# A change to a kernel

A Trainium2 kernel in raw Bass. Each change is traced through the code before it is run; then its result is given, and at the end why.

## The inputs

The reference program's inputs, by name, type and shape:

~~~text
x: float32 [8, 112, 512]
ctx_1024: float32 [8, 375, 256]
L0_attn_wq: float32 [512, 512]
L0_attn_wk: float32 [512, 512]
L0_attn_wv: float32 [512, 512]
L0_attn_wo: float32 [512, 512]
L0_xattn_Wq: float32 [512, 2048]
L0_xattn_Wk: float32 [256, 2048]
L0_xattn_Wv: float32 [256, 2048]
L0_xattn_Wo: float32 [2048, 512]
L0_xattn_gq: float32 [128]
L0_xattn_gk: float32 [128]
L0_ffn_gate_w: float32 [8, 512]
L0_ffn_gate_bias: float32 [8]
L0_ffn_shared_gw: float32 [1408, 512]
L0_ffn_shared_dw: float32 [512, 704]
L0_ffn_up_w: float32 [8, 704, 512]
L0_ffn_down_w: float32 [8, 512, 352]
~~~

## The kernel

This version passes the check below. Parts that the changes do not touch are left out, as marked.

~~~python
from contextlib import ExitStack
import concourse.bass as bass
from concourse import mybir
F32 = mybir.dt.float32
F32R = mybir.dt.float32r
U32 = mybir.dt.uint32
ALU = mybir.AluOpType
ACT = mybir.ActivationFunctionType
AX_X = mybir.AxisListType.X
P = 128
BANK = 512
B, T, D = 8, 112, 512
TOK = B * T
DC = D // P
HALF = B // 2
# ... lines 16 to 21 left out
QUADS = SA_HEADS // QUAD
SA_SCALE = float(SA_DH) ** -0.5
XA_HEADS, XA_DH = 16, 128
KV, CD = 375, 256
CC = CD // P
KT_N = 3
KT = KV // KT_N
KVP = KV + 1
PAIRS = XA_HEADS // 2
PW = 2 * XA_DH
# ... lines 32 to 37 left out
TILES = TOK // P
UNIT_W = DC * 2 * HID + HC * D
# ... lines 40 to 42 left out
def hold(eng, sem, i, per, n):
    if isinstance(i, int) and i * per + n <= 0:
        return
    eng.wait_ge(sem, i * per + n)
# ... lines 47 to 54 left out
def round_high(pool, hi, raw, zero):
    zeros = zero[0:raw.shape[0], 0:1]
    if len(raw.shape) == 3:
        zeros = zeros.unsqueeze(2)
    return pool.tensor_tensor(hi, raw, zeros.broadcast_to(list(raw.shape)), ALU.add)
def three_products(pe, out, st_hi, st_lo, mv_hi, mv_lo, first, last):
    pe.matmul(out, st_hi, mv_hi, start=first, stop=False)
    pe.matmul(out, st_lo, mv_hi, start=False, stop=False)
    return pe.matmul(out, st_hi, mv_lo, start=False, stop=last)
def layer_norm_stages(env, sem, x, rows, tiles, groups=1):
# ... lines 65 to 85 left out
def turn_stages(nc, env, sem, norm_done, banks):
    resid, hi, lo, ident = env["resid"], env["xT_hi"], env["xT_lo"], env["ident"]
# ... lines 88 to 98 left out
    def low(dve, b):
        dve.wait_ge(sem["turn_hi"], b + 1)
        dve.tensor_tensor(lo[:, :, b * T:(b + 1) * T], views[b % 2], hi[:, :, b * T:(b + 1) * T].bitcast(F32),
                          ALU.subtract).then_inc(sem["turn_lo"], 1)
# ... lines 103 to 109 stand in the diff
    ctx_hi, ctx_lo = env["ctx_hi"], env["ctx_lo"]
    ln_stat = layer_norm_stages(env, env["self_norm"], resid, T, B)[0]
    with ExitStack() as es:
        def sb(name, shape, dt=F32):
            return es.enter_context(nc.sbuf_tensor("sa_" + name, shape, dt))
        def ps(name, shape):
            return es.enter_context(nc.psum_tensor("sa_" + name, shape, F32))
        xT_raw = sb("xT_raw", [P, DC, TOK])
        ctx_raw = sb("ctx_raw", [P, CC, B // 2 * KV])
        wv_raw = sb("wv_raw", [P, DC, D])
        wv_hi, wv_lo = sb("wv_hi", [P, DC, D], F32R), sb("wv_lo", [P, DC, D], F32R)
        w_raw = sb("w_raw", [P, 3, D])
        w_hi, w_lo = sb("w_hi", [P, 3, D], F32R), sb("w_lo", [P, 3, D], F32R)
        V = sb("V", [P, B, D])
# ... lines 124 to 127 left out
        probsT = sb("probsT", [P, 2, QUAD * T])
        o_nat = sb("o_nat", [P, 2, P])
        oT_hi, oT_lo = sb("oT_hi", [P, 2, T], F32R), sb("oT_lo", [P, 2, T], F32R)
# ... lines 131 to 134 left out
        o_ps = ps("o_ps", [P, BANK])
        y_ps = ps("y_ps", [P, BANK])
        proj_ps = ps("proj_ps", [P, BANK])
# ... lines 138 to 144 stand in the diff
        def split_qk_hi(pool, i, q):
            hold(pool, sem["qk_loaded"], i, 16, 16 * (q + 1))
            hold(pool, sem["proj_ready"], i, 4, 4 * q)
            round_high(pool, w_hi[:, 0:2, :], w_raw[:, 0:2, :], env["zero"]).then_inc(sem["qk_hi_done"], 1)
        def split_wo_hi(pool, i, q):
# ... lines 150 to 155 stand in the diff
                return None
            return 4 * (s // B) + p
        @block.sync
        def _(sp):
# ... lines 160 to 162 left out
            sp.dma_start(w_raw[:, 0:2, :], w_quads[0, :, 0:2, :]).then_inc(sem["qk_loaded"], 16)
            sp.dma_start(w_raw[:, 2, :], w_quads[0, :, 2, :]).then_inc(sem["wo_loaded"], 16)
            sp.dma_start(resid[0:T, :, :], x).then_inc(sem["x_loaded"], 16)
# ... lines 166 to 176 stand in the diff
            pool.memset(mask[:], 0.0).then_inc(sem["consts_set"], 1)
            pool.memset(env["neg_half"][:], -0.5).then_inc(sem["consts_set"], 1)
            pool.memset(env["ones"][:], 1.0).then_inc(sem["consts_set"], 1)
            pool.memset(env["zero"][:], 0.0).then_inc(sem["consts_set"], 1)
# ... lines 181 to 187 left out
            for half in range(2):
                cols = slice(half * (B // 2) * KV, (half + 1) * (B // 2) * KV)
                pool.wait_ge(sem["ctx_loaded"], 16 * (half + 1))
                round_high(pool, ctx_hi[:, :, cols], ctx_raw[:], env["zero"]).then_inc(sem["ctx_hi_done"], 1)
                pool.wait_ge(sem["ctx_hi_done"], half + 1)
                pool.tensor_tensor(ctx_lo[:, :, cols], ctx_raw[:], ctx_hi[:, :, cols].bitcast(F32),
                                   ALU.subtract).then_inc(sem["ctx_lo_done"], 1)
            def slot(s, i):
                if s % B == 5 and s // B + 1 < QUADS:
# ... lines 197 to 202 stand in the diff
            for c in range(DC):
                act.wait_ge(sem[f"wv_{c}_loaded"], 16)
                act.copy(wv_hi[:, c, :], wv_raw[:, c, :]).then_inc(sem["wv_hi_done"], 1)
# ... lines 206 to 208 left out
                act.wait_ge(sem["v_ready"], b + 1)
                act.copy(V[0:T, b, :], scores_ps[0:T, b % QUAD, :]).then_inc(sem["v_copied"], 1)
# ... lines 211 to 220 left out
                    hold(act, sem["oT_ready"], i, B, u + 1)
                    hold(act, sem["y_ready"], i, B, u - 1)
                    act.copy(oT_hi[:, u % 2, :], o_ps[:, 0:T]).then_inc(sem["oT_hi_done"], 1)
                u = s - 2
                if 0 <= u < N:
                    hold(act, sem["probsT_ready"], i, B, u + 1)
                    hold(act, sem["o_ready"], i, B, u - 1)
# ... lines 228 to 234 left out
                    hold(act, sem["probsT_ready"], i, B, u - 3)
# ... lines 236 to 245 left out
                                  ALU.subtract).then_inc(sem["wv_lo_done"], 1)
                dve.wait_ge(sem["xT_hi_done"], c + 1)
                dve.tensor_tensor(xT_lo[:, c, :], xT_raw[:, c, :], xT_hi[:, c, :].bitcast(F32),
                                  ALU.subtract).then_inc(sem["xT_lo_done"], 1)
# ... lines 250 to 264 left out
                    hold(dve, sem["oT_hi_done"], i, B, u + 1)
                    dve.tensor_tensor(oT_lo[:, u % 2, :], o_ps[:, 0:T], oT_hi[:, u % 2, :].bitcast(F32),
                                      ALU.subtract).then_inc(sem["oT_lo_done"], 1)
# ... lines 268 to 288 left out
                    hold(dve, sem["o_ready"], i, B, u + 1)
                    hold(dve, sem["inv_ready"], i, B, u + 1)
                    hold(dve, sem["oT_ready"], i, B, u - 1)
# ... lines 292 to 294 left out
                                      ALU.mult).then_inc(sem["o_scaled"], 1)
                u = s - 4
                if u >= 0:
                    hold(dve, sem["y_ready"], i, B, u + 1)
                    hold(dve, sem["y_added"], i, B, u)
                    dve.tensor_tensor(resid[0:T, u % B, :], resid[0:T, u % B, :], y_ps[0:T, :],
                                      ALU.add).then_inc(sem["y_added"], 1)
# ... lines 302 to 304 left out
                        dve.wait_ge(sem["y_added"], u + 1)
# ... lines 306 to 308 left out
        def _(pe):
            for start in range(0, B, QUAD):
                for c in range(DC):
                    pe.wait_ge(sem["wv_lo_done"], c + 1)
                    pe.wait_ge(sem["xT_lo_done"], c + 1)
                    for b in range(start, start + QUAD):
                        if start and c == 0:
                            pe.wait_ge(sem["v_copied"], b - QUAD + 1)
# ... lines 317 to 320 left out
                            mm.then_inc(sem["v_ready"], 1)
            def project(i, p):
                hold(pe, sem["qk_lo_done"], i, 1, p // 4 + 1)
                hold(pe, sem["proj_copied"], i, 4, p)
                g = p // 2 % 2
                for c in range(DC):
                    w = slice(c * P, (c + 1) * P)
                    mm = three_products(pe, proj_ps[:, 0:HT], w_hi[:, p % 2, w], w_lo[:, p % 2, w],
                                        xT_hi[:, c, g * HT:(g + 1) * HT], xT_lo[:, c, g * HT:(g + 1) * HT],
                                        c == 0, c == DC - 1)
                mm.then_inc(sem["proj_ready"], 1)
            project(0, 0)
            project(0, 1)
            pe.wait_ge(sem["v_copied"], B)
            pe.wait_ge(sem["consts_set"], 7)
            def slot(s, i):
                u = s - 4
                if u >= 0:
                    hold(pe, sem["o_scaled"], i, B, u + 1)
                    pe.transpose(o_ps[:, 0:T], o_nat[0:T, u % 2, :], ident[0:T, 0:T]).then_inc(sem["oT_ready"], 1)
# ... lines 341 to 355 left out
                    mm.then_inc(sem["probsT_ready"], 1)
# ... lines 357 to 362 left out
                    hold(pe, sem["oT_lo_done"], i, B, u)
# ... lines 364 to 367 left out
                    mm.then_inc(sem["o_ready"], 1)
                u = s - 4
                if u >= 0:
                    hold(pe, sem["wo_lo_done"], i, 1, u // B + 1)
                    hold(pe, sem["oT_lo_done"], i, B, u + 1)
                    hold(pe, sem["y_added"], i, B, u)
                    three_products(pe, y_ps[0:T, :], oT_hi[:, u % 2, :], oT_lo[:, u % 2, :], w_hi[:, 2, :], w_lo[:, 2, :],
# ... lines 375 to 382 stand in the diff
    ln_power, ln_apply = layer_norm_stages(env, env["self_norm"], resid, T, B)[1:]
    next_stat = layer_norm_stages(env, env["cross_norm"], resid, T, B)[0]
    with ExitStack() as es:
        def sb(name, shape, dt=F32):
            return es.enter_context(nc.sbuf_tensor("xa_" + name, shape, dt))
        def ps(name, shape):
            return es.enter_context(nc.psum_tensor("xa_" + name, shape, F32))
        wq_raw, wk_raw, wv_raw, wo_raw = (sb("wq_raw", [P, DC, PW]), sb("wk_raw", [P, CC, PW]),
                                          sb("wv_raw", [P, CC, PW]), sb("wo_raw", [P, 2, D]))
        wq_hi, wq_lo = sb("wq_hi", [P, DC, PW], F32R), sb("wq_lo", [P, DC, PW], F32R)
        wk_hi, wk_lo = sb("wk_hi", [P, CC, PW], F32R), sb("wk_lo", [P, CC, PW], F32R)
        wv_hi, wv_lo = sb("wv_hi", [P, CC, PW], F32R), sb("wv_lo", [P, CC, PW], F32R)
        wo_hi, wo_lo = sb("wo_hi", [P, 2, D], F32R), sb("wo_lo", [P, 2, D], F32R)
# ... lines 396 to 398 left out
        q_ms, q_scale = sb("q_ms", [P, 2, 2, HALF]), sb("q_scale", [P, 2, 2, HALF])
        k_sq, k_hat = sb("k_sq", [P, KT_N * PW]), sb("k_hat", [P, KT_N * PW])
# ... lines 401 to 424 stand in the diff
        def split_hi(pool, i, q, name, raw, hi, done, per, count):
            hold(pool, sem[name + "_loaded"], i, 16, 16 * (q + 1))
            hold(pool, sem[done], i, per, count)
            round_high(pool, hi[:], raw[:], env["zero"]).then_inc(sem[name + "_hi_done"], 1)
        def split_lo(dve, i, q, name, raw, hi, lo):
# ... lines 430 to 444 stand in the diff
                     (wq_raw, "wq", slice(0, 4 * PW)), (wo_raw, "wo", slice(8 * PW, 12 * PW)))
            for raw, name, cols in loads:
# ... lines 447 to 458 stand in the diff
            pool.memset(kT_lo[:, :, KV:KVP].bitcast(F32), 0.0).then_inc(sem["pads_set"], 1)
# ... lines 460 to 466 stand in the diff
                               ALU.mult).then_inc(sem["gain_ready"], 1)
            def query_scale(i, k):
                g = k % 2
                hold(pool, sem["qms_done"], i, 2, k + 1)
                hold(pool, sem["exp_done"], i, 2 * B, B * (k - 1))
# ... lines 472 to 479 stand in the diff
                    pool.tensor_tensor(k_ms[0:KT, :], k_ss[0:KT, :], sum_eps[0:KT, :], ALU.add).then_inc(sem["kms_done"], 1)
                    hold(pool, sem["kms_done"], i, B, u + 1)
# ... lines 482 to 488 stand in the diff
                    q = s // B + 1
                    split_hi(pool, i, q, "wk", wk_raw, wk_hi, "k_ready", 2 * B, 2 * B * q)
                u = s - 1
                if 0 <= u < N:
                    hold(pool, sem["inv_done"], i, B, u + 1)
# ... lines 494 to 501 stand in the diff
                if s == 0:
# ... lines 503 to 505 left out
        def _(act):
            def queries_out(i, p):
                g, h = p // 2 % 2, p % 2
                hold(act, sem["q_ready"], i, 4, p + 1)
                act.activation(qT_hi[:, h, g * HT:(g + 1) * HT], y_ps[:, 0:HT], ACT.Copy,
                               scale=gain[:, 0:1]).then_inc(sem["q_hi_done"], 1)
                if h == 0:
# ... lines 513 to 539 stand in the diff
                    hold(act, sem["probsT_ready"], i, B, u - 1)
                    for h in range(2):
                        act.activation(probs[0:T, u % 2, h, :], scores_ps[0:T, h, 0:KV], ACT.Exp,
# ... lines 543 to 557 stand in the diff
                if s == 0:
# ... lines 559 to 563 left out
            run_slots(act, slot, HEAD, LAG, PAIRS)
        @block.vector
# ... lines 566 to 572 stand in the diff
                hold(dve, sem["q_sq_done"], i, 4, p + 1)
                dve.scalar_tensor_tensor(out=qT_lo[:, h, cols], in0=y_ps[:, 0:HT], scalar=gain[:, 0:1],
                                         in1=qT_hi[:, h, cols].bitcast(F32), op0=ALU.mult,
                                         op1=ALU.subtract).then_inc(sem["q_lo_done"], 1)
            def mean_squares(i, k):
                hold(dve, sem["qss_ready"], i, 2, k + 1)
                hold(dve, sem["q_scale_done"], i, 2, k - 1)
# ... lines 580 to 599 stand in the diff
                    dve.tensor_tensor(resid[0:T, u % B, :], resid[0:T, u % B, :], y_ps[0:T, :],
                                      ALU.add).then_inc(sem["y_added"], 1)
                    if u >= N - B:
                        dve.wait_ge(sem["y_added"], u + 1)
# ... lines 604 to 619 stand in the diff
                    hold(dve, sem["bias_ready"], i, B, u)
                    dve.tensor_reduce(row_max[0:T, u % 2, :], scores_ps[0:T, :, 0:KV], AX_X, ALU.max).then_inc(sem["max_done"], 1)
# ... lines 622 to 624 left out
                    dve.scalar_tensor_tensor(out=bias[0:T, u % 2, :], in0=row_max[0:T, u % 2, :], scalar=-1.0,
                                             in1=q_scale[0:T, u % B // HALF, :, u % HALF], op0=ALU.mult,
# ... lines 627 to 651 stand in the diff
                k = squares_after(s)
                if k is not None:
# ... lines 654 to 664 left out
        def _(pe):
            def project(out, u, tile, w_hi, w_lo):
                cols = slice(u % B * KV + tile * KT, u % B * KV + (tile + 1) * KT)
                for c in range(CC):
                    mm = three_products(pe, out, ctx_hi[:, c, cols], ctx_lo[:, c, cols], w_hi[:, c, :], w_lo[:, c, :],
                                        c == 0, c == CC - 1)
                return mm
            def queries(i, p):
                g, h = p // 2 % 2, p % 2
                hold(pe, sem["wq_lo_done"], i, 1, p // 4 + 1)
                hold(pe, sem["q_lo_done"], i, 4, p)
                for c in range(DC):
                    w = slice(h * XA_DH, (h + 1) * XA_DH)
                    mm = three_products(pe, y_ps[:, 0:HT], wq_hi[:, c, w], wq_lo[:, c, w],
                                        xT_hi[:, c, g * HT:(g + 1) * HT], xT_lo[:, c, g * HT:(g + 1) * HT],
                                        c == 0, c == DC - 1)
                mm.then_inc(sem["q_ready"], 1)
            def sum_squares(i, k):
                hold(pe, sem["q_sq_done"], i, 4, 2 * k + 2)
                hold(pe, sem["q_lo_done"], i, 4, 2 * k + 2)
                for h in range(2):
                    for b in range(HALF):
                        at = h * HALF + b
# ... lines 688 to 693 stand in the diff
                    hold(pe, sem["wk_lo_done"], i, 1, u // B + 1)
# ... lines 695 to 725 stand in the diff
                    hold(pe, sem["q_lo_done"], i, 4, 4 * (u // B) + 2 * (u % B // HALF) + 2)
                    hold(pe, sem["exp_done"], i, 2 * B, 2 * u)
                    cols = slice(u % B * T, (u % B + 1) * T)
# ... lines 729 to 733 left out
                if 0 <= u < N:
                    hold(pe, sem["probs_done"], i, B, u + 1)
# ... lines 736 to 767 stand in the diff
                        turn(pe, b)
                    pe.wait_ge(sem["turn_lo"], B)
                    queries(0, 0)
# ... lines 771 to 777 stand in the diff
                if k is not None:
# ... lines 779 to 781 left out
def experts(nc, env, gateT, gate_bias, w_units, sorted_x, sorted_y, out):
# ... lines 783 to 786 left out
    RING = 3
    with ExitStack() as es:
        def sb(name, shape, dt=F32):
            return es.enter_context(nc.sbuf_tensor("ex_" + name, shape, dt))
        def ps(name, shape):
            return es.enter_context(nc.psum_tensor("ex_" + name, shape, F32))
        rows = sb("rows", [P, TILES, D])
        raw = sb("raw", [P, RING, UNIT_W])
# ... lines 795 to 806 left out
        before, every = sb("before", [P, P]), sb("every", [P, P])
# ... lines 808 to 819 left out
        y_ps = ps("y_ps", [P, 2, BANK])
        turn_ps = ps("turn_ps", [P, 2, BANK])
# ... lines 822 to 828 left out
        sem = {n: es.enter_context(nc.semaphore("ex_" + n)) for n in names + LN_SEMS + TURN_SEMS}
# ... lines 830 to 853 left out
                    sp.wait_ge(sem["y_ready"], downs_before(u - RING + 1))
# ... lines 855 to 902 left out
            round_high(pool, gate_hi[:], gate_w[:], env["zero"]).then_inc(sem["gate_hi_done"], 1)
# ... lines 904 to 932 left out
                    pool.wait_ge(sem["y_ready"], TILES)
                round_high(pool, h_hi[0:m, c, cols], h_full[0:m, k % 2, :], env["zero"]).then_inc(sem["h_hi_done"], 1)
# ... lines 935 to 981 left out
                    act.wait_ge(sem["y_ready"], TILES)
# ... lines 983 to 1094 left out
                dve.wait_ge(sem["y_ready"], n + 1)
# ... lines 1096 to 1103 left out
                dve.wait_ge(sem["y_ready"], n + 1)
# ... lines 1105 to 1158 left out
        def _(pe):
# ... lines 1160 to 1213 left out
                mm.then_inc(sem["y_ready"], 1)
# ... lines 1215 to 1248 left out
                mm.then_inc(sem["y_ready"], 1)
# ... lines 1250 to 1274 left out
            for k in range(1, UPS):
# ... lines 1276 to 1284 stand in the diff
        env = {
            "resid": sb("resid", [P, B, D]),
            "xT_hi": sb("xT_hi", [P, DC, TOK], F32R),
            "xT_lo": sb("xT_lo", [P, DC, TOK], F32R),
            "ident": sb("ident", [P, P]),
            "neg_half": sb("neg_half", [P, 8]),
            "ones": sb("ones", [P, 2]),
            "zero": sb("zero", [P, 1]),
            "ln_stats": sb("ln_stats", [P, B, 6]),
            "ln_mv": sb("ln_mv", [P, B, 2]),
            "ln_rstd": sb("ln_rstd", [P, B]),
        }
        for norm in ("self_norm", "cross_norm"):
            env[norm] = {n: es.enter_context(nc.semaphore(f"{norm}_{n}")) for n in LN_SEMS}
# ... lines 1299 to 1306 stand in the diff
    import concourse.bacc as bacc
# ... lines 1308 to 1312 left out
    ctx = a["ctx_1024"]
# ... lines 1314 to 1320 left out
        cols = slice(q * PW, (q + 1) * PW)
# ... lines 1322 to 1334 left out
    arrays = {
# ... lines 1336 to 1341 stand in the diff
        "gains": np.stack([a["L0_xattn_gq"], a["L0_xattn_gk"]], axis=1),
        "gateT": chunks(a["L0_ffn_gate_w"].T),
# ... lines 1344 to 1353 left out
~~~

## The check

Each version is built for the chip and then run in the instruction-level simulator with its race detector on. The run must end, and the outputs must be finite and agree with the reference within bounds. A version can fail by a data race, a semaphore race, a deadlock, NaN or inf, wrong values, a read of memory that it has not written, or a refusal by the build. The simulator fills memory that was never written with NaN and refuses most reads of bytes that still belong to an earlier tile.

## Change 1, to the kernel above

~~~diff
--- before.py
+++ after.py
@@ -103,7 +103,7 @@
     return turn, high, low
 LN_SEMS = ["ln_stat", "ln_mean", "ln_eps", "ln_pow", "ln_done"]
 TURN_SEMS = ["turned", "turn_hi", "turn_lo"]
-def self_attention(nc, env, xT, x, ctxT, wvT, w_quads):
+def self_attention(nc, env, xT, x, ctxT, ctx_nat, wvT, w_quads, ctx_split):
     LAG, HEAD = 4, 5
     N = QUADS * B
     resid, xT_hi, xT_lo, ident = env["resid"], env["xT_hi"], env["xT_lo"], env["ident"]
@@ -138,7 +138,8 @@
         names = """x_loaded qk_loaded wo_loaded ctx_loaded xT_hi_done xT_lo_done wv_hi_done wv_lo_done
             consts_set ctx_hi_done ctx_lo_done v_ready v_copied proj_ready proj_copied qk_hi_done qk_lo_done wo_hi_done
             wo_lo_done scores_ready masked_done max_ready negmax_ready exp_done probsT_ready probsT_copied o_ready inv_ready
-            o_scaled oT_ready oT_hi_done oT_lo_done y_ready y_added""".split()
+            o_scaled oT_ready oT_hi_done oT_lo_done y_ready y_added
+            nat_loaded nat_hi_done nat_lo_done nat_stored""".split()
         names += [f"{array}_{c}_loaded" for array in ("wv", "xT") for c in range(DC)]
         sem = {n: es.enter_context(nc.semaphore("sa_" + n)) for n in names}
         block = es.enter_context(nc.Block())
@@ -150,6 +151,17 @@
             hold(pool, sem["wo_loaded"], i, 16, 16 * (q + 1))
             hold(pool, sem["y_ready"], i, B, B * q)
             round_high(pool, w_hi[:, 2, :], w_raw[:, 2, :], env["zero"]).then_inc(sem["wo_hi_done"], 1)
+        flat, spare = xT_raw[:].rearrange("p c t -> p (c t)"), wv_raw[:].rearrange("p c n -> p (c n)")
+        NAT = 2 * KT_N * CD
+        def nat(view, lo):
+            return view[0:KT, lo:lo + NAT].rearrange("p (b n) -> p b n", b=2)
+        nat_raw, nat_hi, nat_lo = nat(flat, 0), nat(flat, NAT).bitcast(F32R), nat(spare, 0).bitcast(F32R)
+        def split_nat(pool, i, r):
+            hold(pool, sem["nat_loaded"], i, 16, 16 * (r + 1))
+            hold(pool, sem["nat_stored"], i, 32, 32 * r)
+            round_high(pool, nat_hi, nat_raw, env["zero"]).then_inc(sem["nat_hi_done"], 1)
+            hold(pool, sem["nat_hi_done"], i, 1, r + 1)
+            pool.tensor_tensor(nat_lo, nat_raw, nat_hi.bitcast(F32), ALU.subtract).then_inc(sem["nat_lo_done"], 1)
         def proj_in(s):
             p = {1: 2, 2: 3, 6: 4, 7: 5}.get(s % B)
             if p is None or 4 * (s // B) + p >= 4 * QUADS:
@@ -166,11 +178,24 @@
             sp.dma_start(ctx_raw[:], ctxT[:, :, 0:B // 2 * KV]).then_inc(sem["ctx_loaded"], 16)
             sp.wait_ge(sem["ctx_lo_done"], 1)
             sp.dma_start(ctx_raw[:], ctxT[:, :, B // 2 * KV:B * KV]).then_inc(sem["ctx_loaded"], 16)
+            def load_nat(r):
+                sp.dma_start(nat_raw, ctx_nat[r]).then_inc(sem["nat_loaded"], 16)
+            def store_nat(r):
+                sp.dma_start(ctx_split[r, :, 0], nat_hi.bitcast(F32)).then_inc(sem["nat_stored"], 16)
+                sp.dma_start(ctx_split[r, :, 1], nat_lo.bitcast(F32)).then_inc(sem["nat_stored"], 16)
+            sp.wait_ge(sem["xT_lo_done"], DC)
+            load_nat(0)
             with sp.Fori(1, QUADS) as q:
                 sp.wait_ge(sem["qk_lo_done"], q)
                 sp.dma_start(w_raw[:, 0:2, :], w_quads[q, :, 0:2, :]).then_inc(sem["qk_loaded"], 16)
+                sp.wait_ge(sem["nat_lo_done"], q)
+                store_nat(q - 1)
+                load_nat(q)
                 sp.wait_ge(sem["wo_lo_done"], q)
                 sp.dma_start(w_raw[:, 2, :], w_quads[q, :, 2, :]).then_inc(sem["wo_loaded"], 16)
+            sp.wait_ge(sem["nat_lo_done"], QUADS)
+            store_nat(QUADS - 1)
+            sp.wait_ge(sem["nat_stored"], 32 * QUADS)
         @block.gpsimd
         def _(pool):
             pool.memset(ident[:], 0.0).then_inc(sem["consts_set"], 1)
@@ -197,6 +222,10 @@
                     split_qk_hi(pool, i, s // B + 1)
                 if s % B == 4 and s // B >= 1:
                     split_wo_hi(pool, i, s // B)
+                if s % B == 7 and s // B < QUADS:
+                    if s < B:
+                        pool.wait_ge(sem["wv_lo_done"], DC)
+                    split_nat(pool, i, s // B)
             run_slots(pool, slot, HEAD, LAG, QUADS)
         @block.scalar
         def _(act):
@@ -375,8 +404,8 @@
                                    True, True).then_inc(sem["y_ready"], 1)
             run_slots(pe, slot, HEAD, LAG, QUADS)
     return sorted(handle.num for handle in sem.values())
-def cross_attention(nc, env, w_pairs, gains, ended):
-    LAG, HEAD = 3, 3
+def cross_attention(nc, env, w_pairs, gains, ctx_split, ended):
+    LAG, HEAD = 5, 5
     N = PAIRS * B
     resid, xT_hi, xT_lo, ident = env["resid"], env["xT_hi"], env["xT_lo"], env["ident"]
     ctx_hi, ctx_lo = env["ctx_hi"], env["ctx_lo"]
@@ -401,24 +430,26 @@
         k_ss, k_ms, k_inv = sb("k_ss", [P, 2 * KT_N]), sb("k_ms", [P, 2 * KT_N]), sb("k_inv", [P, 2 * KT_N])
         sum_eps = sb("sum_eps", [P, 2 * KT_N])
         kT_hi, kT_lo = sb("kT_hi", [P, 2, KVP], F32R), sb("kT_lo", [P, 2, KVP], F32R)
-        V = sb("V", [P, 4, KT_N * PW])
+        nat = sb("nat", [P, 2, 2, KT_N * CD], F32R)
         probs = sb("probs", [P, 2, 2, KV])
-        probsT = sb("probsT", [P, 2, 2, KT_N * T])
-        oT_hi, oT_lo = sb("oT_hi", [P, 2, 2, T], F32R), sb("oT_lo", [P, 2, 2, T], F32R)
+        probsT_hi, probsT_lo = sb("probsT_hi", [P, 2, KT_N * T], F32R), sb("probsT_lo", [P, 2, KT_N * T], F32R)
+        cT_hi, cT_lo = sb("cT_hi", [P, CC, 2, 2 * T], F32R), sb("cT_lo", [P, CC, 2, 2 * T], F32R)
+        oT_hi, oT_lo = sb("oT_hi", [P, 2, 2 * T], F32R), sb("oT_lo", [P, 2, 2 * T], F32R)
         row_max, bias = sb("row_max", [P, 2, 2]), sb("bias", [P, 2, 2])
         row_sum, inv_sum = sb("row_sum", [P, 2, 2]), sb("inv_sum", [P, 2, 2])
         k01_ps = ps("k01_ps", [P, BANK])
-        kv2_ps = ps("kv2_ps", [P, BANK])
-        v01_ps = ps("v01_ps", [P, BANK])
+        k2_ps = ps("k2_ps", [P, BANK])
+        c_ps = ps("c_ps", [P, BANK])
         turn_ps = ps("turn_ps", [P, 2, BANK])
         scores_ps = ps("scores_ps", [P, 2, BANK])
         y_ps = ps("y_ps", [P, BANK])
         names = """wq_loaded wk_loaded wv_loaded wo_loaded gains_loaded gain_ready pads_set
             wq_hi_done wq_lo_done wk_hi_done wk_lo_done wv_hi_done wv_lo_done wo_hi_done wo_lo_done
             q_ready q_hi_done q_sq_done q_lo_done qss_ready qms_done q_scale_done
-            k_ready k_sq_done kss_done kms_done kinv_done khat_done v_ready v_copied
+            k_ready k_sq_done kss_done kms_done kinv_done khat_done
             kT_ready kT_hi_done kT_lo_done scores_ready max_done bias_ready exp_done inv_done probs_done
-            probsT_ready probsT_0_done probsT_1_done o_ready oT_hi_done oT_lo_done y_ready y_added""".split()
+            probsT_ready probsT_hi_done probsT_lo_done c_ready cT_hi_done cT_lo_done o_ready oT_hi_done oT_lo_done
+            y_ready y_added nat_0_loaded nat_1_loaded""".split()
         sem = {n: es.enter_context(nc.semaphore("xa_" + n)) for n in names + TURN_SEMS}
         turn, turn_high, turn_low = turn_stages(nc, env, sem, env["self_norm"]["ln_done"], [scores_ps[:, 0], scores_ps[:, 1]])
         block = es.enter_context(nc.Block())
@@ -430,15 +461,21 @@
             hold(dve, sem[name + "_hi_done"], i, 1, q + 1)
             dve.tensor_tensor(lo[:], raw[:], hi[:].bitcast(F32), ALU.subtract).then_inc(sem[name + "_lo_done"], 1)
         def proj_after(s):
-            p = {1: 2, 2: 3, 5: 4, 6: 5}.get(s % B)
+            p = {1: 2, 3: 3, 5: 4, 7: 5}.get(s % B)
             if p is None or 4 * (s // B) + p >= 4 * PAIRS:
                 return None
             return 4 * (s // B) + p
         def squares_after(s):
-            k = {3: 1, 7: 2}.get(s % B)
-            if k is None or 2 * (s // B) + k >= 2 * PAIRS:
+            k = {0: 0, 4: 1}.get(s % B)
+            if s == 0 or k is None or 2 * (s // B) + k >= 2 * PAIRS:
                 return None
             return 2 * (s // B) + k
+        def joined_in(s):
+            if s % 2 or s < 4 or s - 3 >= N:
+                return None
+            return (s - 4) // 2
+        c_view = c_ps[:, 0:CC * 2 * T].rearrange("p (c h t) -> p c h t", c=CC, h=2)
+        o_view = y_ps[:, 0:4 * T].rearrange("p (h t) -> p h t", h=2)
         @block.sync
         def _(sp):
             loads = ((wk_raw, "wk", slice(4 * PW, 6 * PW)), (wv_raw, "wv", slice(6 * PW, 8 * PW)),
@@ -447,12 +484,28 @@
                 sp.dma_start(raw[:].rearrange("p a n -> p (a n)"), w_pairs[0, :, cols]).then_inc(sem[name + "_loaded"], 16)
                 if name == "wq":
                     sp.dma_start(gain_in[:], gains).then_inc(sem["gains_loaded"], 16)
+            def load_nat(b, i, u):
+                if u >= 2:
+                    hold(sp, sem["c_ready"], i, B, u - 1)
+                sp.dma_start(nat[0:KT, b % 2].bitcast(F32), ctx_split[b // 2, :, :, b % 2, :]).then_inc(sem[f"nat_{b % 2}_loaded"], 16)
+            def load_weights(q, name):
+                raw, cols = {name: (raw, cols) for raw, name, cols in loads}[name]
+                sp.wait_ge(sem[name + "_lo_done"], q)
+                sp.dma_start(raw[:].rearrange("p a n -> p (a n)"), w_pairs[q, :, cols]).then_inc(sem[name + "_loaded"], 16)
+            load_nat(0, 0, 0)
+            load_nat(1, 0, 1)
             sp.sem_clear(range(ended[0], ended[-1] + 1))
-            with sp.Fori(1, PAIRS) as q:
-                for raw, name, cols in loads[2:3] + loads[0:2] + loads[3:4]:
-                    sp.wait_ge(sem[name + "_lo_done"], q)
-                    sp.dma_start(raw[:].rearrange("p a n -> p (a n)"),
-                                 w_pairs[q, :, cols]).then_inc(sem[name + "_loaded"], 16)
+            with sp.Fori(0, PAIRS - 1) as i:
+                load_weights(i + 1, "wq")
+                load_weights(i + 1, "wk")
+                load_nat(2, i, 2)
+                load_weights(i + 1, "wv")
+                load_nat(3, i, 3)
+                load_weights(i + 1, "wo")
+                for u in range(4, B + 2):
+                    load_nat(u % B, i, u)
+            for u in range(N - B + 2, N):
+                load_nat(u % B, 0, u)
         @block.gpsimd
         def _(pool):
             pool.memset(kT_hi[:, :, KV:KVP].bitcast(F32), 0.0).then_inc(sem["pads_set"], 1)
@@ -460,7 +513,6 @@
             pool.memset(sum_eps[:], XA_DH * RMS_EPS).then_inc(sem["pads_set"], 1)
             ln_power(pool)
             split_hi(pool, 0, 0, "wk", wk_raw, wk_hi, "k_ready", B, 0)
-            split_hi(pool, 0, 0, "wv", wv_raw, wv_hi, "v_ready", 2 * B, 0)
             split_hi(pool, 0, 0, "wq", wq_raw, wq_hi, "q_ready", 4, 0)
             pool.wait_ge(sem["gains_loaded"], 16)
             pool.tensor_scalar(gain[:], gain_in[:, 0:1], gain_in[:, 1:2], XA_SCALE * XA_DH, ALU.mult,
@@ -472,8 +524,10 @@
                 pool.tensor_tensor(q_scale[0:T, g], q_ms[0:T, g], env["neg_half"][0:T, 0:2 * HALF].rearrange(
                     "p (a b) -> p a b", a=2), ALU.pow).then_inc(sem["q_scale_done"], 1)
             def slot(s, i):
-                if s % B == 0 and 1 <= s // B < PAIRS:
-                    split_hi(pool, i, s // B, "wv", wv_raw, wv_hi, "v_ready", 2 * B, 2 * B * (s // B))
+                if s % B == 3 and s // B < PAIRS:
+                    split_hi(pool, i, s // B, "wv", wv_raw, wv_hi, "o_ready", HALF, HALF * (s // B))
+                if s % B == 4 and s // B < PAIRS:
+                    split_hi(pool, i, s // B, "wo", wo_raw, wo_hi, "y_ready", B, B * (s // B))
                 u = s
                 if u < N:
                     hold(pool, sem["kss_done"], i, B, u + 1)
@@ -482,7 +536,7 @@
                     hold(pool, sem["khat_done"], i, 2 * B, 2 * u)
                     pool.tensor_tensor(k_inv[0:KT, :], k_ms[0:KT, :], env["neg_half"][0:KT, 0:2 * KT_N],
                                        ALU.pow).then_inc(sem["kinv_done"], 1)
-                if s % B == 3 and s // B + 1 < PAIRS:
+                if s % B == 4 and s // B + 1 < PAIRS:
                     q = s // B + 1
                     split_hi(pool, i, q, "wq", wq_raw, wq_hi, "q_ready", 4, 4 * q)
                 if s % B == 7 and s // B + 1 < PAIRS:
@@ -494,8 +548,6 @@
                     pool.tensor_tensor(probs[0:T, u % 2], probs[0:T, u % 2],
                                        inv_sum[0:T, u % 2, :].unsqueeze(2).broadcast_to([T, 2, KV]),
                                        ALU.mult).then_inc(sem["probs_done"], 1)
-                if s % B == 2 and s // B < PAIRS:
-                    split_hi(pool, i, s // B, "wo", wo_raw, wo_hi, "y_ready", B, B * (s // B))
                 k = squares_after(s)
                 if k is not None:
                     query_scale(i, k)
@@ -513,27 +565,30 @@
                     hold(act, sem["qss_ready"], i, 2, p // 2)
                 act.activation(q_sq[:, h, :], y_ps[:, 0:HT], ACT.Square).then_inc(sem["q_sq_done"], 1)
             def slot(s, i):
+                u = s - 3
+                if 0 <= u < N:
+                    hold(act, sem["c_ready"], i, B, u + 1)
+                    if u % 2 == 0:
+                        hold(act, sem["o_ready"], i, HALF, u // 2)
+                    act.copy(cT_hi[:, :, :, u % 2 * T:(u % 2 + 1) * T], c_view).then_inc(sem["cT_hi_done"], 1)
                 u = s
                 if u < N:
                     hold(act, sem["k_ready"], i, 2 * B, 2 * u + 1)
                     hold(act, sem["kss_done"], i, B, u)
                     act.activation(k_sq[0:KT, 0:2 * PW], k01_ps[0:KT, :], ACT.Square).then_inc(sem["k_sq_done"], 1)
-                    hold(act, sem["k_ready"], i, 2 * B, 2 * u + 2)
-                    act.activation(k_sq[0:KT, 2 * PW:3 * PW], kv2_ps[0:KT, 0:PW], ACT.Square).then_inc(sem["k_sq_done"], 1)
                 u = s - 1
                 if 0 <= u < N:
                     hold(act, sem["kT_ready"], i, B, u + 1)
                     act.copy(kT_hi[:, :, 0:KV], turn_ps[:, :, 0:KV]).then_inc(sem["kT_hi_done"], 1)
                 u = s
                 if u < N:
-                    hold(act, sem["v_ready"], i, 2 * B, 2 * u + 1)
-                    hold(act, sem["o_ready"], i, B, u - 3)
-                    act.copy(V[0:KT, u % 4, 0:2 * PW], v01_ps[0:KT, :]).then_inc(sem["v_copied"], 1)
+                    hold(act, sem["k_ready"], i, 2 * B, 2 * u + 2)
+                    act.activation(k_sq[0:KT, 2 * PW:3 * PW], k2_ps[0:KT, 0:PW], ACT.Square).then_inc(sem["k_sq_done"], 1)
                 u = s - 2
                 if 0 <= u < N:
                     hold(act, sem["probsT_ready"], i, B, u + 1)
-                    hold(act, sem["o_ready"], i, B, u - 1)
-                    act.copy(probsT[0:KT, u % 2, 0, :], turn_ps[0:KT, 0, 0:KT_N * T]).then_inc(sem["probsT_0_done"], 1)
+                    hold(act, sem["c_ready"], i, B, u)
+                    act.copy(probsT_hi[0:KT], turn_ps[0:KT, :, 0:KT_N * T]).then_inc(sem["probsT_hi_done"], 1)
                 u = s - 1
                 if 0 <= u < N:
                     hold(act, sem["bias_ready"], i, B, u + 1)
@@ -543,15 +598,11 @@
                                        bias=bias[0:T, u % 2, h:h + 1],
                                        scale=q_scale[0:T, u % B // HALF, h, u % HALF:u % HALF + 1],
                                        accum_out=row_sum[0:T, u % 2, h:h + 1]).then_inc(sem["exp_done"], 1)
-                u = s
-                if u < N:
-                    hold(act, sem["v_ready"], i, 2 * B, 2 * u + 2)
-                    act.copy(V[0:KT, u % 4, 2 * PW:3 * PW], kv2_ps[0:KT, PW:2 * PW]).then_inc(sem["v_copied"], 1)
-                u = s - 2
-                if 0 <= u < N:
-                    hold(act, sem["o_ready"], i, B, u + 1)
-                    hold(act, sem["y_ready"], i, B, u - 1)
-                    act.copy(oT_hi[:, u % 2], turn_ps[:, :, 0:T]).then_inc(sem["oT_hi_done"], 1)
+                j = joined_in(s)
+                if j is not None:
+                    hold(act, sem["o_ready"], i, HALF, j + 1)
+                    hold(act, sem["y_ready"], i, B, 2 * j)
+                    act.copy(oT_hi[:], o_view).then_inc(sem["oT_hi_done"], 1)
                 p = proj_after(s)
                 if p is not None:
                     queries_out(i, p)
@@ -566,7 +617,6 @@
         def _(dve):
             ln_apply(dve)
             split_lo(dve, 0, 0, "wk", wk_raw, wk_hi, wk_lo)
-            split_lo(dve, 0, 0, "wv", wv_raw, wv_hi, wv_lo)
             def queries_out(i, p):
                 g, h = p // 2 % 2, p % 2
                 cols = slice(g * HT, (g + 1) * HT)
@@ -580,20 +630,18 @@
                 dve.tensor_scalar(q_ms[0:T, k % 2].rearrange("p a b -> p (a b)"), y_ps[0:T, 0:2 * HALF], XA_DH * RMS_EPS,
                                   None, ALU.add).then_inc(sem["qms_done"], 1)
             def slot(s, i):
-                if s % B == 0 and 1 <= s // B < PAIRS:
-                    split_lo(dve, i, s // B, "wv", wv_raw, wv_hi, wv_lo)
-                u = s
-                if u < N:
-                    hold(dve, sem["k_sq_done"], i, 2 * B, 2 * u + 2)
-                    hold(dve, sem["kms_done"], i, B, u)
-                    dve.tensor_reduce(k_ss[0:KT, :], k_sq[0:KT, :].rearrange("p (a d) -> p a d", d=XA_DH), AX_X,
-                                      ALU.add).then_inc(sem["kss_done"], 1)
+                u = s - 3
+                if 0 <= u < N:
+                    hold(dve, sem["cT_hi_done"], i, B, u + 1)
+                    part = slice(u % 2 * T, (u % 2 + 1) * T)
+                    dve.tensor_tensor(cT_lo[:, :, :, part], c_view, cT_hi[:, :, :, part].bitcast(F32),
+                                      ALU.subtract).then_inc(sem["cT_lo_done"], 1)
                 u = s - 1
                 if 0 <= u < N:
                     hold(dve, sem["kT_hi_done"], i, B, u + 1)
                     dve.tensor_tensor(kT_lo[:, :, 0:KV], turn_ps[:, :, 0:KV], kT_hi[:, :, 0:KV].bitcast(F32),
                                       ALU.subtract).then_inc(sem["kT_lo_done"], 1)
-                u = s - 3
+                u = s - 5
                 if 0 <= u < N:
                     hold(dve, sem["y_ready"], i, B, u + 1)
                     hold(dve, sem["y_added"], i, B, u)
@@ -604,16 +652,10 @@
                         next_stat(dve, u % B)
                 u = s
                 if u < N:
-                    hold(dve, sem["kinv_done"], i, B, u + 1)
-                    hold(dve, sem["kT_ready"], i, B, u)
-                    dve.tensor_tensor(k_hat[0:KT, 0:2 * PW].rearrange("p (a d) -> p a d", d=XA_DH),
-                                      k01_ps[0:KT, :].rearrange("p (a d) -> p a d", d=XA_DH),
-                                      k_inv[0:KT, 0:4].unsqueeze(2).broadcast_to([KT, 4, XA_DH]),
-                                      ALU.mult).then_inc(sem["khat_done"], 1)
-                    dve.tensor_tensor(k_hat[0:KT, 2 * PW:3 * PW].rearrange("p (a d) -> p a d", d=XA_DH),
-                                      kv2_ps[0:KT, 0:PW].rearrange("p (a d) -> p a d", d=XA_DH),
-                                      k_inv[0:KT, 4:6].unsqueeze(2).broadcast_to([KT, 2, XA_DH]),
-                                      ALU.mult).then_inc(sem["khat_done"], 1)
+                    hold(dve, sem["k_sq_done"], i, 2 * B, 2 * u + 2)
+                    hold(dve, sem["kms_done"], i, B, u)
+                    dve.tensor_reduce(k_ss[0:KT, :], k_sq[0:KT, :].rearrange("p (a d) -> p a d", d=XA_DH), AX_X,
+                                      ALU.add).then_inc(sem["kss_done"], 1)
                 u = s - 1
                 if 0 <= u < N:
                     hold(dve, sem["scores_ready"], i, B, u + 1)
@@ -627,25 +669,38 @@
                                              op1=ALU.mult).then_inc(sem["bias_ready"], 1)
                 u = s - 2
                 if 0 <= u < N:
-                    hold(dve, sem["probsT_ready"], i, B, u + 1)
-                    hold(dve, sem["o_ready"], i, B, u - 1)
-                    dve.tensor_copy(probsT[0:KT, u % 2, 1, :], turn_ps[0:KT, 1, 0:KT_N * T]).then_inc(sem["probsT_1_done"], 1)
-                if s % B == 3 and s // B + 1 < PAIRS:
-                    split_lo(dve, i, s // B + 1, "wq", wq_raw, wq_hi, wq_lo)
-                if s % B == 7 and s // B + 1 < PAIRS:
-                    split_lo(dve, i, s // B + 1, "wk", wk_raw, wk_hi, wk_lo)
+                    hold(dve, sem["probsT_hi_done"], i, B, u + 1)
+                    dve.tensor_tensor(probsT_lo[0:KT], turn_ps[0:KT, :, 0:KT_N * T], probsT_hi[0:KT].bitcast(F32),
+                                      ALU.subtract).then_inc(sem["probsT_lo_done"], 1)
+                u = s
+                if u < N:
+                    hold(dve, sem["kinv_done"], i, B, u + 1)
+                    hold(dve, sem["kT_ready"], i, B, u)
+                    dve.tensor_tensor(k_hat[0:KT, 0:2 * PW].rearrange("p (a d) -> p a d", d=XA_DH),
+                                      k01_ps[0:KT, :].rearrange("p (a d) -> p a d", d=XA_DH),
+                                      k_inv[0:KT, 0:4].unsqueeze(2).broadcast_to([KT, 4, XA_DH]),
+                                      ALU.mult).then_inc(sem["khat_done"], 1)
+                    dve.tensor_tensor(k_hat[0:KT, 2 * PW:3 * PW].rearrange("p (a d) -> p a d", d=XA_DH),
+                                      k2_ps[0:KT, 0:PW].rearrange("p (a d) -> p a d", d=XA_DH),
+                                      k_inv[0:KT, 4:6].unsqueeze(2).broadcast_to([KT, 2, XA_DH]),
+                                      ALU.mult).then_inc(sem["khat_done"], 1)
                 u = s - 1
                 if 0 <= u < N:
                     hold(dve, sem["exp_done"], i, 2 * B, 2 * (u + 1))
                     hold(dve, sem["probs_done"], i, B, u - 1)
                     dve.reciprocal(inv_sum[0:T, u % 2, :], row_sum[0:T, u % 2, :]).then_inc(sem["inv_done"], 1)
-                u = s - 2
-                if 0 <= u < N:
-                    hold(dve, sem["oT_hi_done"], i, B, u + 1)
-                    dve.tensor_tensor(oT_lo[:, u % 2], turn_ps[:, :, 0:T], oT_hi[:, u % 2].bitcast(F32),
-                                      ALU.subtract).then_inc(sem["oT_lo_done"], 1)
-                if s % B == 2 and s // B < PAIRS:
+                if s % B == 3 and s // B < PAIRS:
+                    split_lo(dve, i, s // B, "wv", wv_raw, wv_hi, wv_lo)
+                if s % B == 4 and s // B < PAIRS:
                     split_lo(dve, i, s // B, "wo", wo_raw, wo_hi, wo_lo)
+                if s % B == 7 and s // B + 1 < PAIRS:
+                    split_lo(dve, i, s // B + 1, "wk", wk_raw, wk_hi, wk_lo)
+                j = joined_in(s)
+                if j is not None:
+                    hold(dve, sem["oT_hi_done"], i, HALF, j + 1)
+                    dve.tensor_tensor(oT_lo[:], o_view, oT_hi[:].bitcast(F32), ALU.subtract).then_inc(sem["oT_lo_done"], 1)
+                if s % B == 4 and s // B + 1 < PAIRS:
+                    split_lo(dve, i, s // B + 1, "wq", wq_raw, wq_hi, wq_lo)
                 p = proj_after(s)
                 if p is not None:
                     queries_out(i, p)
@@ -688,6 +743,27 @@
                         mm = pe.matmul(y_ps[0:T, at:at + 1], q_sq[:, h, b * T:(b + 1) * T], env["ones"][:, 0:1],
                                        start=True, stop=True)
                 mm.then_inc(sem["qss_ready"], 1)
+            def context_of(u, i):
+                hold(pe, sem["probsT_lo_done"], i, B, u + 1)
+                hold(pe, sem[f"nat_{u % 2}_loaded"], i, 16 * HALF, 16 * (u // 2 + 1))
+                hold(pe, sem["cT_lo_done"], i, B, u)
+                for c in range(CC):
+                    for t in range(KT_N):
+                        at = slice(t * CD + c * P, t * CD + (c + 1) * P)
+                        cols = slice(t * T, (t + 1) * T)
+                        mm = three_products(pe, c_view[:, c], nat[0:KT, u % 2, 0, at], nat[0:KT, u % 2, 1, at],
+                                            probsT_hi[0:KT, :, cols], probsT_lo[0:KT, :, cols], t == 0, t == KT_N - 1)
+                mm.then_inc(sem["c_ready"], 1)
+            def join(s, i, j):
+                hold(pe, sem["wv_lo_done"], i, 1, j // HALF + 1)
+                hold(pe, sem["cT_lo_done"], i, B, 2 * j + 2)
+                hold(pe, sem["y_added"], i, B, s - 4)
+                for h in range(2):
+                    w = slice(h * XA_DH, (h + 1) * XA_DH)
+                    for c in range(CC):
+                        mm = three_products(pe, o_view[:, h], wv_hi[:, c, w], wv_lo[:, c, w], cT_hi[:, c, h], cT_lo[:, c, h],
+                                            c == 0, c == CC - 1)
+                mm.then_inc(sem["o_ready"], 1)
             def slot(s, i):
                 u = s
                 if u < N:
@@ -695,31 +771,28 @@
                     hold(pe, sem["khat_done"], i, 2 * B, 2 * u)
                     project(k01_ps[0:KT, 0:PW], u, 0, wk_hi, wk_lo)
                     project(k01_ps[0:KT, PW:2 * PW], u, 1, wk_hi, wk_lo).then_inc(sem["k_ready"], 1)
-                    hold(pe, sem["v_copied"], i, 2 * B, 2 * u)
-                    project(kv2_ps[0:KT, 0:PW], u, 2, wk_hi, wk_lo).then_inc(sem["k_ready"], 1)
                 u = s - 1
                 if 0 <= u < N:
                     hold(pe, sem["khat_done"], i, 2 * B, 2 * u + 2)
-                    hold(pe, sem["oT_lo_done"], i, B, u - 1)
+                    hold(pe, sem["probsT_lo_done"], i, B, u - 1)
                     for h in range(2):
                         for t in range(KT_N):
                             at = (2 * t + h) * XA_DH
                             mm = pe.transpose(turn_ps[:, h, t * KT:(t + 1) * KT], k_hat[0:KT, at:at + XA_DH], ident[0:KT, 0:KT])
                     mm.then_inc(sem["kT_ready"], 1)
-                u = s - 3
+                u = s - 5
                 if 0 <= u < N:
                     hold(pe, sem["wo_lo_done"], i, 1, u // B + 1)
-                    hold(pe, sem["oT_lo_done"], i, B, u + 1)
+                    hold(pe, sem["oT_lo_done"], i, HALF, u // 2 + 1)
                     read_out(s, i)
+                    part = slice(u % 2 * T, (u % 2 + 1) * T)
                     for h in range(2):
-                        mm = three_products(pe, y_ps[0:T, :], oT_hi[:, u % 2, h, :], oT_lo[:, u % 2, h, :], wo_hi[:, h, :],
+                        mm = three_products(pe, y_ps[0:T, :], oT_hi[:, h, part], oT_lo[:, h, part], wo_hi[:, h, :],
                                             wo_lo[:, h, :], h == 0, h == 1)
                     mm.then_inc(sem["y_ready"], 1)
                 u = s
                 if u < N:
-                    hold(pe, sem["wv_lo_done"], i, 1, u // B + 1)
-                    project(v01_ps[0:KT, 0:PW], u, 0, wv_hi, wv_lo)
-                    project(v01_ps[0:KT, PW:2 * PW], u, 1, wv_hi, wv_lo).then_inc(sem["v_ready"], 1)
+                    project(k2_ps[0:KT, 0:PW], u, 2, wk_hi, wk_lo).then_inc(sem["k_ready"], 1)
                 u = s - 1
                 if 0 <= u < N:
                     hold(pe, sem["kT_lo_done"], i, B, u + 1)
@@ -736,32 +809,25 @@
                     if s - 1 < N:
                         hold(pe, sem["kT_lo_done"], i, B, u + 2)
                     else:
-                        hold(pe, sem["oT_lo_done"], i, B, u)
+                        hold(pe, sem["probsT_lo_done"], i, B, u)
                     for h in range(2):
                         for t in range(KT_N):
                             mm = pe.transpose(turn_ps[0:KT, h, t * T:(t + 1) * T], probs[0:T, u % 2, h, t * KT:(t + 1) * KT],
                                               ident[0:T, 0:T])
                     mm.then_inc(sem["probsT_ready"], 1)
-                u = s
-                if u < N:
-                    hold(pe, sem["khat_done"], i, 2 * B, 2 * u + 2)
-                    project(kv2_ps[0:KT, PW:2 * PW], u, 2, wv_hi, wv_lo).then_inc(sem["v_ready"], 1)
+                p, k, j = proj_after(s), squares_after(s), joined_in(s)
+                if p is not None:
+                    hold(pe, sem["y_added"], i, B, s - 4)
+                    queries(i, p)
+                if j is not None:
+                    join(s, i, j)
                 u = s - 2
                 if 0 <= u < N:
-                    hold(pe, sem["v_copied"], i, 2 * B, 2 * u + 2)
-                    for h in range(2):
-                        hold(pe, sem[f"probsT_{h}_done"], i, B, u + 1)
-                        for t in range(KT_N):
-                            at = (2 * t + h) * XA_DH
-                            mm = pe.matmul(turn_ps[:, h, 0:T], V[0:KT, u % 4, at:at + XA_DH],
-                                           probsT[0:KT, u % 2, h, t * T:(t + 1) * T], start=(t == 0), stop=(t == KT_N - 1))
-                    mm.then_inc(sem["o_ready"], 1)
-                p, k = proj_after(s), squares_after(s)
-                if p is not None:
-                    hold(pe, sem["y_added"], i, B, s - 2)
-                    queries(i, p)
+                    context_of(u, i)
                 if k is not None:
-                    hold(pe, sem["y_added"], i, B, s - 2)
+                    hold(pe, sem["y_added"], i, B, s - 4)
+                    if j is not None:
+                        hold(pe, sem["oT_lo_done"], i, HALF, j + 1)
                     sum_squares(i, k)
                 if s == 0:
                     for b in range(B):
@@ -771,7 +837,7 @@
                     queries(0, 1)
                     sum_squares(0, 0)
             def read_out(s, i):
-                hold(pe, sem["y_added"], i, B, s - 3)
+                hold(pe, sem["y_added"], i, B, s - 5)
                 p, k = proj_after(s - 1), squares_after(s - 1)
                 if p is not None:
                     hold(pe, sem["q_lo_done"], i, 4, p + 1)
@@ -1276,9 +1342,10 @@
                 dense_up(k, UPS + NB)
             for t in range(TILES):
                 dense_down(1, t, TILES + NB)
-def decoder_layer(nc, xT, x, ctxT, wvT, w_quads, w_pairs, gains, gateT, gate_bias, w_units, out):
+def decoder_layer(nc, xT, x, ctxT, ctx_nat, wvT, w_quads, w_pairs, gains, gateT, gate_bias, w_units, out):
     sorted_x = nc.dram_tensor("sorted_x", (SLOT_TILES * P, D), F32, kind="Internal").ap()
     sorted_y = nc.dram_tensor("sorted_y", (SLOT_TILES * P, D), F32, kind="Internal").ap()
+    ctx_split = nc.dram_tensor("ctx_split", (B // 2, KT, 2, 2, KT_N * CD), F32, kind="Internal").ap()
     with ExitStack() as es:
         def sb(name, shape, dt=F32):
             return es.enter_context(nc.sbuf_tensor(name, shape, dt))
@@ -1299,8 +1366,8 @@
         with ExitStack() as ctx_es:
             for name in ("ctx_hi", "ctx_lo"):
                 env[name] = ctx_es.enter_context(nc.sbuf_tensor(name, [P, CC, B * KV], F32R))
-            ended = self_attention(nc, env, xT, x, ctxT, wvT, w_quads)
-            cross_attention(nc, env, w_pairs, gains, ended)
+            ended = self_attention(nc, env, xT, x, ctxT, ctx_nat, wvT, w_quads, ctx_split)
+            cross_attention(nc, env, w_pairs, gains, ctx_split, ended)
         experts(nc, env, gateT, gate_bias, w_units, sorted_x, sorted_y, out)
 def kernel(**inputs):
     import numpy as np
@@ -1336,6 +1403,7 @@
         "xT": chunks(x.reshape(TOK, D).T),
         "x_rows": x.transpose(1, 0, 2),
         "ctxT": chunks(ctx.reshape(B * KV, CD).T),
+        "ctx_nat": ctx.reshape(B // 2, 2, KT_N, KT, CD).transpose(0, 3, 1, 2, 4).reshape(B // 2, KT, 2, KT_N * CD),
         "wvT": chunks(a["L0_attn_wv"].T),
         "w_quads": np.stack(quads),
         "w_pairs": np.stack(pairs),
~~~

### Trace

1. Hunks, in order.
- `self_attention` takes `ctx_nat` and `ctx_split`, gains four `nat_*` semaphores, and views parts of `xT_raw` and `wv_raw` as `nat_raw`, `nat_hi`, `nat_lo`.
- SP loads `nat_raw`, stores the halves to DRAM `ctx_split`, and drains `nat_stored`. Pool runs `split_nat` at `s % B == 7`.
- `cross_attention`: `LAG, HEAD` go from 3, 3 to 5, 5. `V` becomes `nat`; `probsT` becomes a hi/lo pair; `cT_*` is new; `oT_*` covers two batches. Banks `kv2_ps` and `v01_ps` become `k2_ps` and `c_ps`.
- `proj_after`, `squares_after` and `joined_in` set new slots. `o_view` lies in `y_ps`.
- SP's weight loop now also loads `nat`.
- Pool and DVE splits move: wv to slot 3, wo to 4, wq from 3 to 4; wk stays at 7.
- ACT, DVE and PE exchange value projection for `context_of` and `join`. The host adds `ctx_nat`.

2. Do the borrowed buffers overlap live data? `flat` has 4*896 = 3584 floats per partition and two pieces of NAT = 2*3*256 = 1536 end at 3072. `spare` has 2048. SP waits `xT_lo_done` >= DC before the first load; each DVE low part follows its ACT or other high part through a semaphore. Pool waits `wv_lo_done` >= DC before its first write to `spare`. Closed by those two waits.

3. Do the DRAM writes precede their reads? Round r: `nat_loaded` reaches 16(r+1), Pool holds `nat_stored` at 32r, writes hi, waits, writes lo. SP waits `nat_lo_done` >= q before `store_nat(q - 1)` and `load_nat(q)`. The load overwrites only `nat_raw`, which the finished subtraction has read. Two stores share one semaphore, but the waits ask for the full 32 per round, and the next round's stores cannot be issued until Pool has passed that hold. The last line waits `32 * QUADS` before the cross block reads. The Trainium skill's DMA page says only the full count means landed, and that is what is waited for.

4. `nat` in the cross block: parity b % 2. `load_nat(.., u)` waits `c_ready` >= u-1, so u-2 on the same parity has been consumed. `context_of(u)` waits `16 * (u // 2 + 1)` on its parity. Loop i ends at u = 8i+9; after i = 6 that is 57, and the final range starts at 58. The rows 0:KT read are the rows loaded. Closed.

5. `c_ps` is single. `context_of(u)` at slot u+2 holds `cT_lo_done` >= u; batch u-1 is copied at the start of ACT and DVE slot u+2, so no circular wait appears. `c_view` has 2*2*112 = 448 columns, one bank. For each c, three t-products with `start` at t = 0 finish before the next c opens its group. `cT` halves: an even u waits `o_ready` >= u//2, the join of the preceding pair. Closed.

6. `y_ps` is shared by output, queries, squares and joins. Queries fall at odd slots and joins at even slots.
- At s = 4, join 0 follows query p = 3 at s = 3 with no output and no `read_out` between. Is p = 3 still being read? The join waits `cT_lo_done` >= 2, which DVE issues in slot 4 after its slot-3 `queries_out`; `cT_hi_done` stands behind ACT's slot-3 read in the same way. VectorE and ScalarE queues are strict FIFO.
- At s = 5, output u = 0 waits `oT_lo_done` >= 1 for join 0, and the shown part of `read_out` looks up `squares_after(4)`.
- At s = 4 and 8 the squares wait `oT_lo_done` >= j+1. Closed as far as printed.

7. Loop boundaries: the body of `run_slots` is left out. What do its callers imply? In self-attention with HEAD 5, `s % B == 5 and s // B + 1 < QUADS` splits the next qk, and `s % B == 4 and s // B >= 1` splits the current wo. If slots 4..11 formed the loop, the wo guard would be false at 4 and wo would miss its splits; if 6..13 formed it, qk at slot 13 would ask for one group too many on the last trip. Eight slots starting at HEAD fit both. QUADS - 1 trips match the weight loads and the per-trip counts. The natural reading is head slots 0..HEAD-1, slots HEAD..HEAD+7 with a register i of 0..groups-2, then the unrolled tail. The trip count itself is not printed.

8. The Python guards use the slot number s, not s + 8i, so inside the loop they are decided once for s = 5..12. Each moved split is checked on the last trip, i = 6, slots 53..60.
- wv at s = 11: q = 1, so 1 + 6 = 7, a valid pair.
- wo at s = 12: 7, valid.
- wk at s = 7: next pair 1 + 6 = 7, valid.
- Queries at 5, 7, 9, 11: p = 4..7, plus 24, gives 28..31, valid.
- Squares at 8 and 12: 2 and 3, plus 12, gives 14 and 15, valid.
- wq at s = 12: `s % B == 4 and s // B + 1 < PAIRS` is 2 < 8, true, so q = 2, and 2 + 6 = 8. Only pairs 0..7 exist.

9. Does a load exist for that ninth split? Pool executes `hold(pool, sem["wq_loaded"], i, 16, 16 * (q + 1))` = 6*16 + 48 = 144. SP loads wq once before the loop and once in each of seven `Fori(0, PAIRS - 1)` trips: 8 loads, 128 in all. Nothing else printed raises `wq_loaded`. Pool would wait for ever at slot 60.

10. Is this an off-by-one in the count? At head slot s = 4, i = 0, q = 1 asks for 32; loop trip 0 at s = 12 asks for 48 (q = 2); trip 5 asks for 128 (q = 7); trip 6 asks for 144. So the seven needed splits are already made by trip 5. In the earlier version wq sat at `s % B == 3` with HEAD 3, where the loop's own s = 3 gave q = 1 + i, ending at 7. Raising HEAD past the split's slot moved it across the boundary. DVE hangs too: `split_lo` at s = 12 awaits `wq_hi_done` 9.

11. Remaining places. SP order within a trip: wq, wk, nat 2, wv, nat 3, wo, then nat 4..9. The waits of nat 2, wv, nat 3, wo and nat 4 resolve at slots 2, 3 and 4 and those of nat 5..9 at slots 5..9, without a cycle. Pool's wv hold is `o_ready` 4q; join 3 is at slot 10 and the wv split at slot 11. Pool's wo hold is `y_ready` 8 at slot 12, and PE issues output u = 7 early in slot 12. SBUF: `nat` 12288 bytes equals the old `V`; `cT` adds 7168 bytes per partition; the total cannot be formed.

12. Weighing: the printed buffer and bank accesses close. The wq split in the loop's last trip asks 144 of a semaphore that ends at 128, on every schedule, provided the loop starts at HEAD and makes groups-1 trips. The first is pinned by self-attention; the second is likely but unseen. The forecast is a hang on Pool, with DVE and then the rest stopped behind it.

Verdict before the run: it deadlocks (chance of passing: 12 in 100).

### Result

The version deadlocked.

~~~text
DeadlockException: Deadlock detected!
simulate(): machine quiescent with 31 timeline(s) still parked — deadlock:
  core 0 I-1859: parked on SemWait { wait: SyncWait { sync_type: semaphore, id: 196, ant_name: Some("xa_c_ready"), wait_mode: sem_ge_imm, wait_value: Some(60), wait_reg: None }, receive_overhead_ns: 0 }
  core 0 I-2047: parked on SemWait { wait: SyncWait { sync_type: semaphore, id: 156, ant_name: Some("xa_wq_loaded"), wait_mode: sem_ge_reg, wait_value: None, wait_reg: Some("Pool_tmp_2043") }, receive_overhead_ns: 8 }
  core 0 I-2430: parked on SemWait { wait: SyncWait { sync_type: semaphore, id: 178, ant_name: Some("xa_k_ready"), wait_mode: sem_ge_imm, wait_value: Some(124), wait_reg: None }, receive_overhead_ns: 8 }
  core 0 I-2963: parked on SemWait { wait: SyncWait { sync_type: semaphore, id: 163, ant_name: Some("xa_wq_hi_done"), wait_mode: sem_ge_reg, wait_value: None, wait_reg: Some("DVE_tmp_2960") }, receive_overhead_ns: 7 }
  core 0 I-4383: parked on SemWait { wait: SyncWait { sync_type: semaphore, id: 176, ant_name: Some("xa_qms_done"), wait_mode: sem_ge_imm, wait_value: Some(16), wait_reg: None }, receive_overhead_ns: 29 }
[cut]
~~~

## Trying a fix

Steps 8 to 10 found it. Pool's register wait on `xa_wq_loaded` (I-2047) is the wait for 144; DVE's on `xa_wq_hi_done` (I-2963) follows. Both splits must use a slot giving pairs 1..7; slot 5 also lies between queries p = 3 and p = 4.

~~~diff
--- before.py
+++ after.py
@@ -537,5 +537,5 @@
                     pool.tensor_tensor(k_inv[0:KT, :], k_ms[0:KT, :], env["neg_half"][0:KT, 0:2 * KT_N],
                                        ALU.pow).then_inc(sem["kinv_done"], 1)
-                if s % B == 4 and s // B + 1 < PAIRS:
+                if s % B == 5 and s // B + 1 < PAIRS:
                     q = s // B + 1
                     split_hi(pool, i, q, "wq", wq_raw, wq_hi, "q_ready", 4, 4 * q)
@@ -700,5 +700,5 @@
                     hold(dve, sem["oT_hi_done"], i, HALF, j + 1)
                     dve.tensor_tensor(oT_lo[:], o_view, oT_hi[:].bitcast(F32), ALU.subtract).then_inc(sem["oT_lo_done"], 1)
-                if s % B == 4 and s // B + 1 < PAIRS:
+                if s % B == 5 and s // B + 1 < PAIRS:
                     split_lo(dve, i, s // B + 1, "wq", wq_raw, wq_hi, wq_lo)
                 p = proj_after(s)
~~~

Slot 5 asks for `wq_loaded` 32 to 128 over seven trips, matching the loads; the tail's guard is false. Pool waits for p = 3, already issued. PE's p = 4 waits for the low split, whose DVE predecessors need only PE work before that query, so no cycle appears. No space is added. The remaining risk is a fault in the tail or in values that the hang concealed. Chance of passing: 88 in 100.

The patched version passed the check.

The pass confirms that moving the wq split by one slot, on Pool and DVE, ends the hang, and that no second fault shows in the simulator; it was not run on a chip. This cures the fault: the ninth request is gone. It gives up a slot of lead, since the split now shares slot 5 with query p = 4, which waits for it. The two hunks were not tested apart, and the printed code shows no other split to mend.

## Why change 1 failed

A Python guard in a rolled body is decided once, for the slot number that the body holds, and cannot see the register `i`; a split there runs on all seven trips. The earlier kernel was protected by its head length: with HEAD 3 the body held s = 3 itself, so q = 1 + i ended at 7. HEAD 5 leaves slots 3 and 4 to the head, and the body holds 11 and 12 in their place. A chip would hang too: the code never makes the increment.

The trace in hindsight. Steps 8 to 10 decided it, and they hold. Step 7 inferred the loop bounds, since the body of `run_slots` is left out, and step 12 called the trip count unseen; the result bears both out, because ACT's wait for `xa_k_ready` 124 fits u = 61, the first slot after slots 5 to 60. Step 11's space total was left open; this version got past the build into the simulator. The closing of `y_ps` in step 6 rested partly on left-out lines of `read_out`; the patched version passed with those accesses unchanged. The same step puts all queries at odd slots; `queries(0, 0)` and `queries(0, 1)` run at slot 0, before any join, so its argument is not touched.

To carry over. When the head length of a rolled slot loop or the slot of a guarded split changes, recount for each guarded split which slot number the body now holds, and evaluate its guard with the last register value added, against the number of loads.
